# A change to a kernel

A Trainium2 kernel in Tile for eight cores. Each change is traced through the code before it is run; then its result is given, and at the end why.

## The inputs

The reference program's inputs, by name, type and shape, before any split over the cores:

~~~text
x: bfloat16 [2708, 512]
adj: bfloat16 [2708, 2708]
L1_gnn_Wks: bfloat16 [8, 512, 64]
L1_gnn_Wqs: bfloat16 [8, 512, 64]
L1_gnn_Wvs: bfloat16 [8, 512, 64]
L1_gnn_Wo: bfloat16 [8, 64, 512]
L2_gnn_W1: bfloat16 [512, 512]
L2_gnn_b1: bfloat16 [512]
L2_gnn_W3: bfloat16 [512, 512]
L2_gnn_b3: bfloat16 [512]
L2_gnn_Wf: bfloat16 [512, 512]
L2_gnn_bf: bfloat16 [512]
L3_gnn_W: bfloat16 [512, 512]
L3_gnn_b: bfloat16 [512]
~~~

## The kernel

This version passes the check below.

~~~python
from concourse import mybir
import concourse.bass as bass
from concourse.masks import make_identity
A = mybir.ActivationFunctionType
O = mybir.AluOpType
X = mybir.AxisListType
BF = mybir.dt.bfloat16
F32 = mybir.dt.float32
N = 2708
D = 512
T3 = 3
R = 339
NC = 8
P = 115
QO = (0, 112, 224)
QW = (112, 112, 115)
NB = 22
TB = ((0, 7), (7, 14), (14, 22))
CP = 352
NE = 5
W2 = NC * CP
RP = 340
GRP = [list(range(8))]
ET = mybir.EngineType
SUM_MIN, SUM_MAX = 1e-30, 1e30
SYNC = mybir.DependencyInfo(mybir.DependencyClass.Sync, mybir.DependencyReason.DATA)
def input_shard_spec():
    return {}
def kernel(tc, ins, outs):
    with tc.sbuf_pool(name="sb", bufs=1) as sb, tc.psum_pool(name="ps", bufs=2) as pp:
        with tc.manual_schedule(engines={ET.PE, ET.Activation, ET.DVE, ET.Pool}):
            good, redo = body(tc, ins, outs, sb, pp)
        with tc.If(good < 128):
            redo()
def body(tc, ins, outs, sb, pp):
    nc = tc.nc
    out = outs[0]
    x, adj = ins["x"], ins["adj"]
    pid_s = nc.sync.partition_id()
    start_s = nc.sync.snap((pid_s >> 1) * 677 + (pid_s % 2) * 338).with_bounds(min_val=0, max_val=N - R)
    pid_v = nc.vector.partition_id()
    xo = sb.tile([P, T3, D], BF, name="xo")
    adjn = sb.tile([P, T3, W2], BF, name="adjn", tag="big")
    def cols(t):
        return slice(QO[t], QO[t] + QW[t])
    def zero_pads(flat):
        v = flat.rearrange("p (k c) -> p k c", c=2 * CP)
        nc.gpsimd.memset(v[:, :, R : CP + 1], 0.0)
        nc.gpsimd.memset(v[:, :, CP + R : 2 * CP], 0.0)
    def load_adj(dst, t):
        rows = adj[bass.ds(start_s + QO[t], P), :].rearrange("p (k c) -> p k c", k=4)
        dst = dst.rearrange("p (k c) -> p k c", k=4)
        nc.sync.dma_start(out=dst[:, :, 0:R], in_=rows[:, :, 0:R])
        nc.sync.dma_start(out=dst[:, :, CP + 1 : CP + R], in_=rows[:, :, R : 2 * R - 1])
    xr = x[bass.ds(start_s, P), :]
    nc.sync.dma_start(out=xo[:], in_=bass.AP(xr.tensor, xr.offset, [[D, P], [112 * D, T3], [1, D]], runtime_checks=xr.runtime_checks))
    for t in range(T3):
        zero_pads(adjn[:, t, :])
    for t in range(T3):
        load_adj(adjn[:, t, :], t)
    ones = sb.tile([128, 512], BF, name="ones")
    nc.vector.memset(ones[:], 1.0)
    ident = sb.tile([128, 128], BF, name="ident")
    make_identity(nc, ident[:])
    mhalf = sb.tile([P, 8], F32, name="mhalf")
    nc.vector.memset(mhalf[:], -0.5)
    act0 = sb.tile([P, 8], F32, name="act0")
    HW = 4 * P
    emall = sb.tile([128, NE, 2 * HW + 16], BF, name="em")
    em = [emall[:, i, :] for i in range(NE)]
    for m in em:
        nc.vector.memset(m, 0.0)
    vx = [sb.tile([128, 4, 132], BF, name=f"vx{q}") for q in range(T3)]
    kT = sb.tile([128, T3, 4, 128], BF, name="kT")
    rec = sb.tile([P, T3, NC], F32, name="rec")
    rdeg0 = sb.tile([P, T3], F32, name="rdeg0")
    nc.gpsimd.memset(rec[:], 1.0)
    nc.gpsimd.memset(rdeg0[:], 1.0)
    for v in vx:
        nc.gpsimd.memset(v[:], 1.0)
    nc.gpsimd.memset(kT[:, 2], 0.0)
    nc.scalar.activation(act0[:], mhalf[:], A.Exp)
    def s_tile():
        return pp.tile([128, 2, 512], F32, name="s_ps", tag="s")
    def m_tile(k, shape=None, dt=F32):
        return pp.tile(shape or [128, 512], dt, name=f"m{k}_ps", tag=f"m{k}", bufs=1)
    def c_tile(shape=None, dt=F32):
        return pp.tile(shape or [128, 512], dt, name="c_ps", tag="c")
    warm = m_tile(0)
    def keep_warm(n, first=False):
        for i in range(n):
            nc.tensor.matmul(warm[:, 8:512], ones[:, 0:128], ones[:, 0:504], start=first and i == 0, stop=True, skip_group_check=True)
    keep_warm(14, True)
    h = [sb.tile([128, D], BF, name=f"h{q}") for q in range(T3)]
    nc.gpsimd.memset(h[2][96:128, :], 0.0)
    mv = sb.tile([P, T3, 2], F32, name="mv")
    rstd = sb.tile([P, T3, 2], F32, name="rstd")
    def ln_stats(src, t):
        w = QW[t]
        st = sb.tile([P, 6], F32, name="st", tag="st", bufs=3)
        nc.vector.bn_stats(st[:w], src[:w, t, :])
        nc.vector.bn_aggr(mv[:w, t, :], st[:w])
        nc.gpsimd.tensor_scalar(mv[:w, t, 1:2], mv[:w, t, 1:2], 1e-5, None, O.add)
        nc.gpsimd.tensor_tensor(rstd[:w, t, 0:1], mv[:w, t, 1:2], mhalf[:w, 0:1], O.pow)
        nc.gpsimd.tensor_scalar(rstd[:w, t, 1:2], mv[:w, t, 0:1], rstd[:w, t, 0:1], -1.0, O.mult, O.mult)
    def ln_act(src, t):
        w = QW[t]
        return nc.scalar.activation(h[t][:w], src[:w, t, :], A.Relu, bias=rstd[:w, t, 1:2], scale=rstd[:w, t, 0:1])
    def send(cc, k, dst, src, repeat="R p f -> S p R f"):
        inc = cc.remote_dma_broadcast_einops(dst, src, remote_sem=cc.sems[k], repeat=repeat)
        cc.wait_inc(cc.sems[k], inc, acquire=[dst])
    ROWS = "R b i f -> S (R i) b f"
    def nrows(q):
        return 16 * (TB[q][1] - TB[q][0])
    def send_rows(cc, q, dst, halves=(2,)):
        b0, b1 = TB[q]
        cuts = (b0, b0 + 4, b1) if q in halves else (b0, b1)
        for i in range(len(cuts) - 1):
            rows = h[q][16 * (cuts[i] - b0) : 16 * (cuts[i + 1] - b0), :]
            send(cc, q + i, dst[:, cuts[i] : cuts[i + 1], :], rows.rearrange_multi_partition("(b i) f -> b i f", i=16), ROWS)
    g1 = sb.tile([128, NB, D], BF, name="g1")
    g2 = sb.tile([128, NC * T3 * 528], BF, name="g2")
    vall = g2[:, 0 : NB * 528].rearrange("p (b c) -> p b c", b=NB)
    g2y = vall[:, :, 0:D]
    g2o = g2[:].rearrange("p (r t f) -> p r t f", r=NC, t=T3)
    maskn = sb.tile([128, T3, W2], BF, name="maskn")
    incT = sb.tile([128, NB, RP], BF, name="incT")
    adjT = sb.tile([128, NB, RP], BF, name="adjT")
    cnt = sb.tile([P, T3], F32, name="cnt")
    sv = sb.tile([P, T3], F32, name="sv")
    dsv = sb.tile([P, T3, P], BF, name="dsv")
    def count(t):
        nc.vector.tensor_scalar(maskn[:P, t, :], adjp[:, t, :], 0.0, 0.0, O.is_gt, O.add, accum_out=cnt[:, t : t + 1])
        nc.gpsimd.tensor_scalar(sv[:, t : t + 1], cnt[:, t : t + 1], 1e-24, None, O.max)
        nc.gpsimd.tensor_tensor(sv[:, t : t + 1], sv[:, t : t + 1], mhalf[:, 0:1], O.pow)
    def diag_s(t):
        nc.vector.tensor_scalar(dsv[:, t, :], ident[:P, :P], sv[:, t : t + 1], None, O.mult)
    adjp = sb.tile([P, T3, W2], BF, name="adjp", tag="late")
    def perm(t):
        nc.vector.tensor_copy(adjp[:, t, :].rearrange("p (b r i) -> p b r i", b=NB, r=NC), adjn[:, t, :].rearrange("p (r b i) -> p b r i", b=NB, r=NC))
    def key_block(rows, b):
        return rows[:, 128 * b : 128 * b + 128]
    slots = {}
    def tr_evict(k, dstT, eng):
        q, g = k // 3, k % 3
        tl = slots[k]
        cp = nc.scalar.copy if eng == "A" else nc.vector.tensor_copy
        w = QW[q]
        if g < 2:
            d = dstT[:, 8 * g : 8 * g + 8, cols(q)].rearrange("p (a b) c -> p a b c", a=2)
            cp(d, tl[:, :, 0 : 4 * w].rearrange("p a (b c) -> p a b c", b=4))
        else:
            for a, n in ((0, 4), (1, 2)):
                b0 = 8 * g + 4 * a
                cp(dstT[:, b0 : b0 + n, cols(q)], tl[a][:, 0 : n * w].rearrange("p (b c) -> p b c", b=n))
    def tr_mm(k, with_mask):
        q, g = k // 3, k % 3
        tl = slots[k]
        w = QW[q]
        for i in range(8 if g < 2 else 6):
            bank = tl[:, i // 4, :] if g < 2 else tl[i // 4]
            o = bank[:, (i % 4) * w : (i % 4 + 1) * w]
            if with_mask:
                nc.tensor.matmul(o, key_block(maskn[:w, q, :], 8 * g + i), dsv[:w, q, :w], start=False, stop=True, skip_group_check=True)
            else:
                nc.tensor.matmul(o, key_block(adjp[:w, q, :], 8 * g + i), ident[:w, :w], start=(i % 4 == 0), stop=True, skip_group_check=True)
    def tr_adj(k, eng):
        slots[k] = s_tile() if k % 3 < 2 else [c_tile(), c_tile()]
        tr_mm(k, False)
        tr_evict(k, adjT, eng)
    def tr_inc(k, eng):
        tr_mm(k, True)
        tr_evict(k, incT, eng)
    x1 = sb.tile([P, T3, D], F32, name="x1")
    rs = sb.tile([P, T3], F32, name="rs")
    svb = sb.tile([P, T3], BF, name="svb")
    def row_sum(t):
        scratch = emall[:P].rearrange("p n c -> p (n c)")[:, 0:W2]
        nc.scalar.activation(scratch, adjp[:, t, :], A.Copy, accum_out=rs[:, t : t + 1])
    def row_degree(t):
        nc.gpsimd.tensor_scalar(svb[:, t : t + 1], sv[:, t : t + 1], 1.0, None, O.mult)
        nc.gpsimd.tensor_scalar(sv[:, t : t + 1], svb[:, t : t + 1], 1.0, None, O.mult)
        nc.gpsimd.tensor_scalar(rdeg0[:, t : t + 1], cnt[:, t : t + 1], sv[:, t : t + 1], rs[:, t : t + 1], O.mult, O.add)
    def startup(first_h):
        lasts.append(first_h(0))
        perm(0)
        count(0)
        tr_adj(0, "A")
        tr_adj(1, "A")
        lasts.append(first_h(1))
        keep_warm(6)
        perm(1)
        diag_s(0)
        tr_inc(0, "A")
        count(1)
        tr_adj(2, "D")
        lasts.append(first_h(2))
        tr_inc(1, "A")
        perm(2)
        diag_s(1)
        tr_adj(3, "A")
        tr_inc(2, "D")
    lasts = []
    with tc.collective(replica_groups=GRP, shared_outs=[g1[:]], sems=3) as cc:
        for t in range(T3):
            ln_stats(xo, t)
        def first_h(t):
            a = ln_act(xo, t)
            send_rows(cc, t, g1, ())
            return a
        startup(first_h)
    def wdma(out_, in_, after):
        d = nc.sync.dma_start(out=out_, in_=in_)
        tc.add_manual_dep(d.ins, after.ins.name, SYNC, reason="loads behind the gathers")
    def load_wh(name, ap):
        w = sb.tile([128, 4, NC, 64], BF, name=name)
        for c in range(4):
            wdma(w[:, c], ap[:, c * 128 : (c + 1) * 128, :].rearrange("h p k -> p h k"), last_h)
        return w
    last_h = lasts[-1]
    wk = load_wh("wk", ins["L1_gnn_Wks"])
    wq = load_wh("wq", ins["L1_gnn_Wqs"])
    wv = load_wh("wv", ins["L1_gnn_Wvs"])
    def late_weights(after):
        bvec = sb.tile([128, 2, 4], BF, name="bvec")
        brow = sb.tile([1, 2, D], BF, name="brow")
        b13 = sb.tile([128, 2, 4], F32, name="b13")
        ws = []
        aps = (
            ("wo", ins["L1_gnn_Wo"].rearrange("h k f -> (h k) f")),
            ("w1", ins["L2_gnn_W1"]), ("w3", ins["L2_gnn_W3"]), ("wf", ins["L2_gnn_Wf"]), ("wl", ins["L3_gnn_W"]),
        )
        late = sb.tile([128, len(aps), 4, D], BF, name="late", tag="late")
        for i, (name, ap) in enumerate(aps):
            w = late[:, i]
            wdma(w, ap.rearrange("(c p) f -> p c f", p=128), after)
            ws.append(w)
            if i == 0:
                wdma(bvec[:, 0, :], ins["L2_gnn_b1"].rearrange("(c p) -> p c", p=128), after)
                wdma(bvec[:, 1, :], ins["L2_gnn_b3"].rearrange("(c p) -> p c", p=128), after)
                wdma(brow[:, 0, :], ins["L2_gnn_bf"].rearrange("(o f) -> o f", o=1), after)
                wdma(brow[:, 1, :], ins["L3_gnn_b"].rearrange("(o f) -> o f", o=1), after)
        return ws, bvec, brow, b13
    mrow = sb.tile([P, T3], F32, name="mrow")
    dm = sb.tile([P, T3, P], BF, name="dm")
    dz = sb.tile([128, RP], BF, name="dz")
    id16 = sb.tile([128, 16], BF, name="id16")
    mb = sb.tile([128, RP], BF, name="mb")
    zb = sb.tile([128, RP], BF, name="zb")
    f0 = sb.tile([P, W2 // 2], BF, name="f0", tag="e0", bufs=1)
    f1 = sb.tile([P, T3, W2 // 4], BF, name="f1", tag="th", bufs=1)
    def tie_rows(part):
        hw = W2 // 4
        if part < 3:
            nc.vector.tensor_tensor(f0[:], adjp[:, part, 0 : W2 // 2], adjp[:, part, W2 // 2 :], O.max)
            nc.vector.tensor_tensor(f1[:, part, :], f0[:, 0:hw], f0[:, hw:], O.max)
        else:
            nc.vector.tensor_tensor(f1[:, :, 0:352], f1[:, :, 0:352], f1[:, :, 352:704], O.max)
            nc.vector.tensor_tensor(f1[:, :, 0:176], f1[:, :, 0:176], f1[:, :, 176:352], O.max)
            nc.vector.tensor_reduce(mrow[:], f1[:, :, 0:176], X.X, O.max)
            nc.vector.tensor_scalar(mrow[:], mrow[:], 1.0, None, O.max)
            nc.vector.tensor_copy(id16[:], ident[:, bass.ds(nc.vector.snap(pid_v * 16), 16)])
    def tie_diag():
        for t in range(T3):
            nc.vector.tensor_scalar(dm[:, t, :], ident[:P, :P], mrow[:, t : t + 1], None, O.mult)
    def tie_bcast():
        pm = m_tile(0)
        for t in range(T3):
            nc.tensor.matmul(pm[:, cols(t)], ones[: QW[t], 0:128], dm[: QW[t], t, : QW[t]], start=(t == 0), stop=True, skip_group_check=True)
        nc.vector.tensor_copy(mb[:, 0:R], pm[:, :R])
        nc.vector.tensor_scalar(zb[:, 0:R], mb[:, 0:R], 1.0, None, O.is_equal)
        nc.vector.tensor_tensor(
            dz[:, 0:336].rearrange("p (b i) -> p b i", i=16), zb[:, 0:336].rearrange("p (b i) -> p b i", i=16), id16[:].unsqueeze(1).to_broadcast([128, 21, 16]), O.mult
        )
        nc.vector.tensor_tensor(dz[:, 336:R], zb[:, 336:R], id16[:, 0:3], O.mult)
    flatm = maskn[:].rearrange("p t f -> p (t f)")
    tT = [flatm[:, NB * QO[q] : NB * (QO[q] + QW[q])].rearrange("p (b c) -> p b c", b=NB) for q in range(T3)]
    def tie_mask(q, t):
        w, (b0, b1) = QW[q], TB[t]
        nc.vector.tensor_tensor(
            tT[q][:, b0:b1], adjT[:, b0:b1, cols(q)], mb[:, cols(q)].unsqueeze(1).to_broadcast([128, b1 - b0, w]), O.is_equal
        )
        if t == q:
            base = NB * QO[q] + b0 * w
            blk = flatm[:, base : base + 7 * (w + 16)].rearrange("p (b c) -> p b c", b=7)[:, :, 0:16]
            nc.vector.tensor_tensor(blk, blk, dz[:, QO[q] : QO[q] + 112].rearrange("p (b i) -> p b i", i=16), O.max)
            if q == 2:
                blk = tT[q][:, NB - 1, 112:115]
                nc.vector.tensor_tensor(blk, blk, dz[:, 336:R], O.max)
    qT = sb.tile([128, T3, 4, P], BF, name="qT")
    kall = sb.tile([128, T3, 4, NC * 128], BF, name="kall", tag="big")
    def rows_T(src, w, k):
        pt = m_tile(k, [128, 4, 256], BF)
        hT = sb.tile([128, 4, P], BF, name="hT", tag="hT", bufs=2)
        for c in range(4):
            nc.tensor.matmul(pt[:, c, 0:w], src[:, c * 128 : (c + 1) * 128], ident[:w, :w], is_transpose=True, start=True, stop=True)
        nc.vector.tensor_copy(hT[:, :, 0:w], pt[:, :, 0:w])
        return hT[:, :, 0:w]
    def l0_part(ps, q, a, b):
        for i in range(a, b):
            nc.tensor.matmul(ps[: QW[q], :], incT[:, i, cols(q)], g1[:, i, :], start=(i == 0), stop=(i == NB - 1))
    x1_keep = nc.dram_tensor("x1_keep", [P, T3, D], F32).ap()
    def l0_fin(ps, q):
        w = QW[q]
        nc.vector.reciprocal(rdeg0[:w, q : q + 1], rdeg0[:w, q : q + 1])
        nc.vector.scalar_tensor_tensor(x1[:w, q, :], ps[:w, :], rdeg0[:w, q : q + 1], xo[:w, q, :], O.mult, O.add)
        nc.sync.dma_start(out=x1_keep[:w, q, :], in_=x1[:w, q, :])
        ln_stats(x1, q)
    def proj_T(w, hT, k, done, cuts=(1,)):
        pk = m_tile(k)
        n = hT.shape[2]
        for j in range(4):
            for c in range(4):
                nc.tensor.matmul(
                    pk[:, j * n : (j + 1) * n], w[:, c, 2 * j : 2 * j + 2, :].rearrange("p h k -> p (h k)"), hT[:, c, :],
                    start=(c == 0 and j == 0), stop=(c == 3), skip_group_check=True,
                )
            if j in cuts:
                yield
        done(pk[:, 0 : 4 * n].rearrange("p (j q) -> p j q", j=4))
        yield
    def project(cc, q, ks, with_z=True):
        w = QW[q]
        hT = rows_T(h[q][:w], w, ks[0])
        yield
        def k_done(pk):
            n = nrows(q)
            kv = kT[:, q, :, 0:n].rearrange("p j (i b) -> p j b i", i=16)
            nc.vector.tensor_copy(kv[:, :, 0:7], pk[:, :, 0:112].rearrange("p j (b i) -> p j b i", b=7))
            if w > 112:
                nc.vector.tensor_copy(kv[:, :, 7, 0 : w - 112], pk[:, :, 112:w])
            send(cc, 2 * q, kall[:, q, :, 0 : NC * n].rearrange("p j (r c) -> p j r c", r=NC), kT[:, q, :, 0:n], "R p j f -> S p j R f")
        yield from proj_T(wk, hT, ks[1], k_done)
        pv = m_tile(ks[2])
        for c in range(4):
            nc.tensor.matmul(pv[:w, :], hT[:, c, :], wv[:, c].rearrange("p h k -> p (h k)"), start=(c == 0), stop=(c == 3))
            if c == 1:
                yield
        nc.vector.tensor_copy(
            vx[q][:w, :, 0:130].rearrange("p j (h k) -> p j h k", h=2)[:, :, :, 0:64],
            pv[:w, :].rearrange("p (j h k) -> p j h k", j=4, h=2),
        )
        send(cc, 2 * q + 1, vall[:, TB[q][0] : TB[q][1], :], vx[q][: nrows(q)].rearrange("p j c -> p (j c)").rearrange_multi_partition("(b i) f -> b i f", i=16), ROWS)
        yield
        def q_done(pq):
            if not with_z:
                nc.vector.tensor_copy(qT[:, q, :, 0:w], pq)
                return
            nc.vector.tensor_tensor(qT[:, q, :, 0:w], pq, zb[:, cols(q)].unsqueeze(1).to_broadcast([128, 4, w]), O.mult)
        yield from proj_T(wq, hT, ks[3], q_done, (0, 1, 2) if q else (1,))
    def run(g, n):
        for _ in range(n):
            next(g)
    SEGS = ((0, (0, 1)), (1, (0, 1, 2)), (0, (2,)), (2, (0, 1, 2)))
    units = [(q, t, j, hf, g) for g, (q, ts) in enumerate(SEGS) for t in ts for j in range(4) for hf in range(2)]
    sps, accs = {}, {}
    def unit(u):
        q, t, j, hf, _ = units[u]
        b0, b1 = TB[t]
        return q, t, j, range(b0 + 4 * hf, min(b0 + 4 * hf + 4, b1)), QW[q]
    def qk(u):
        if u >= len(units):
            return
        q, t, j, blocks, w = unit(u)
        sp = sps[u] = s_tile()
        for i, b in enumerate(blocks):
            b0, b1 = TB[t]
            nb = b1 - b0
            for hh in range(2):
                nc.tensor.matmul(
                    sp[:, hh, i * w : (i + 1) * w],
                    kall[hh * 64 : hh * 64 + 64, t, j, b - b0 : b - b0 + 127 * nb + 1 : nb], qT[hh * 64 : hh * 64 + 64, q, j, 0:w],
                    start=(i == 0), stop=True, skip_group_check=True,
                )
    def soft(u):
        q, t, j, blocks, w = unit(u)
        n = len(blocks) * w
        e = sb.tile([128, 2 * HW], BF, name="e", tag="e", bufs=3)
        ev = e[:, 0 : 2 * n].rearrange("p (a b) -> p a b", a=2)
        m = em[u % NE]
        a = nc.scalar.activation(ev, sps.pop(u)[:, :, 0:n], A.Exp, scale=0.125)
        mask = tT[q][:, blocks[0] : blocks[-1] + 1, :].rearrange("p r c -> p (r c)").unsqueeze(1).to_broadcast([128, 2, n])
        nc.vector.tensor_tensor(m[:, 0 : 2 * n].rearrange("p (a b) -> p a b", a=2), ev, mask, O.mult)
        return a
    def av(u):
        q, t, j, blocks, w = unit(u)
        g = units[u][4]
        if g not in accs:
            accs[g] = [c_tile(), c_tile()]
        first, last = TB[SEGS[g][1][0]][0], TB[SEGS[g][1][-1]][1] - 1
        for hh in range(2):
            a = accs[g][(2 * j + hh) // 4]
            col = ((2 * j + hh) % 4) * 65
            for i, b in enumerate(blocks):
                c0 = (hh * len(blocks) + i) * w
                nc.tensor.matmul(
                    a[:, col : col + 65], em[u % NE][:, c0 : c0 + 128], vall[:, b, j * 132 + hh * 65 : j * 132 + hh * 65 + 65],
                    start=(col == 0 and b == first), stop=(b == last), skip_group_check=True,
                )
    spill = sb.tile([P, NC, 65], F32, name="spill", tag="e0", bufs=1)
    def put_aside(g):
        w = QW[SEGS[g][0]]
        for i in range(2):
            nc.vector.tensor_copy(spill[:w, 4 * i : 4 * i + 4].rearrange("p h k -> p (h k)"), accs[g][i][:w, 0:260])
    def attn_out(cc, q, acc, on_act, aside=False):
        w = QW[q]
        oq = sb.tile([P, NC, 64], BF, name="oq", tag="oq", bufs=1)
        for i in range(2):
            v = acc[i][:w, 0:260].rearrange("p (h k) -> p h k", h=4)
            if aside:
                sp = spill[:w, 4 * i : 4 * i + 4]
                nc.vector.tensor_tensor(sp, sp, v, O.add)
                v = sp
            r = rec[:w, q, 4 * i : 4 * i + 4]
            nc.vector.reciprocal(r, v[:, :, 64])
            nc.vector.tensor_tensor(oq[:w, 4 * i : 4 * i + 4], v[:, :, 0:64], r.unsqueeze(2).to_broadcast([w, 4, 64]), O.mult)
        spread = 0 if on_act else 1
        yield
        for _ in range(spread):
            yield
        oT = rows_T(oq[:w].rearrange("p h k -> p (h k)"), w, 0)
        yield
        for _ in range(spread):
            yield
        po = m_tile(1)
        for j in range(4):
            nc.tensor.matmul(po[:w, :], oT[:, j, :], wo[:, j, :], start=(j == 0), stop=(j == 3))
            if j == 1 and spread:
                yield
        for _ in range(spread):
            yield
        nc.vector.tensor_tensor(x1[:w, q, :], po[:w, :], x1[:w, q, :], O.add)
        for _ in range(2 * spread):
            yield
        ln_stats(x1, q)
        for _ in range(2 * spread):
            yield
        if on_act:
            ln_act(x1, q)
        else:
            hp = sb.tile([P, D], BF, name="hp", tag="hp", bufs=1)
            nc.vector.tensor_scalar(hp[:w], x1[:w, q, :], rstd[:w, q, 0:1], rstd[:w, q, 1:2], O.mult, O.add)
            yield
            nc.vector.tensor_scalar(h[q][:w], hp[:w], 0.0, None, O.max)
        if cc is not None:
            send_rows(cc, q, g1)
    def step(u):
        a = soft(u)
        qk(u + 2)
        if u > 0:
            av(u - 1)
        return a
    ORDER = [(0, 0), (1, 0), (2, 0), (0, 1), (0, 2), (1, 1), (1, 2), (2, 1), (2, 2)]
    HEAD = 4
    class Agg:
        def __init__(self, gsrc, aT, live, order=ORDER, head=HEAD):
            self.gsrc, self.aT, self.live = gsrc, aT, live
            two, one = s_tile(), s_tile()
            self.acc = [b[:, 0 : 4 * w].rearrange("p (f c) -> p f c", f=4) for b, w in zip((two[:, 0, :], one[:, 0, :], two[:, 1, :]), QW)]
            self.tail = order[head:]
            self.blocks(order[:head], None)
        def rest(self, chain, pre=()):
            self.live = list(pre)
            self.blocks(self.tail, chain)
            return self.live
        def blocks(self, order, chain):
            for q, t in order:
                for half in range(2):
                    b0, b1 = TB[t]
                    for b in range(b0, b0 + 4) if half == 0 else range(b0 + 4, b1):
                        for f in range(4):
                            nc.tensor.matmul(
                                self.acc[q][:, f, :], self.gsrc[:, b, f * 128 : (f + 1) * 128], self.aT[:, b, cols(q)],
                                start=(f == 0 and b == 0), stop=(b == NB - 1), skip_group_check=True,
                            )
                    for g in self.live:
                        next(g, None)
                if t == 2:
                    self.live.append(chain(q, self.acc[q]))
                    next(self.live[-1])
            if chain is None:
                drain(self.live)
    def drain(live):
        for _ in range(12):
            for g in live:
                next(g, None)
    acc0 = m_tile(1)
    count(2)
    l0_part(acc0, 0, 0, 4)
    tr_adj(4, "A")
    l0_part(acc0, 0, 4, 7)
    tr_inc(3, "A")
    tie_rows(0)
    diag_s(2)
    tr_adj(5, "D")
    tr_inc(4, "A")
    row_sum(0)
    row_degree(0)
    l0_part(acc0, 0, 7, 14)
    tie_rows(1)
    tr_inc(5, "D")
    tr_adj(6, "A")
    l0_part(acc0, 0, 14, 22)
    tr_adj(7, "A")
    l0_fin(acc0, 0)
    tie_rows(2)
    acc1 = m_tile(1)
    l0_part(acc1, 1, 0, 7)
    ln_act(x1, 0)
    tr_inc(6, "A")
    row_sum(1)
    tie_rows(3)
    tie_diag()
    row_degree(1)
    with tc.collective(replica_groups=GRP, shared_outs=[kall[:], g2[:]], sems=6) as cc:
        pr0 = project(cc, 0, (0, 0, 0, 0))
        run(pr0, 1)
        l0_part(acc1, 1, 7, 11)
        run(pr0, 2)
        l0_part(acc1, 1, 11, 14)
        run(pr0, 2)
        tr_inc(7, "A")
        tr_adj(8, "A")
        row_sum(2)
        tie_bcast()
        l0_part(acc1, 1, 14, 17)
        run(pr0, 2)
        l0_part(acc1, 1, 17, 22)
        tr_inc(8, "A")
        l0_fin(acc1, 1)
        tie_mask(0, 0)
        row_degree(2)
        qk(0)
        qk(1)
        acc2 = m_tile(1)
        pr1 = project(cc, 1, (0, 0, 0, 0))
        pr2 = project(cc, 2, (0, 1, 0, 1))
        done = 0
        for u in range(6):
            step(u)
            if u == 2:
                ln_act(x1, 1)
            l0_part(acc2, 2, 2 * u, 2 * u + 2)
            if u >= 3:
                run(pr1, (1, 2, 2)[u - 3])
            if u == 4:
                tie_mask(0, 1)
        l0_part(acc2, 2, 12, 17)
        run(pr1, 2)
        l0_part(acc2, 2, 17, 22)
        l0_fin(acc2, 2)
        run(pr1, 2)
        for u in range(6, 16):
            step(u)
            if u == 7:
                ln_act(x1, 2)
                tie_mask(1, 0)
            if u in (9, 10, 11, 12, 13):
                run(pr2, 1)
    with tc.collective(replica_groups=GRP, shared_outs=[g1[:]], sems=4) as cc:
        hooks = []
        for u in range(16, len(units)):
            a = step(u)
            if u == 16:
                put_aside(0)
            if u == 20:
                (wo, w1, w3, wf, wl), bvec, brow, b13 = late_weights(a)
            if u == 40:
                hooks.append(attn_out(cc, 1, accs[1], False))
            if u == 48:
                hooks.append(attn_out(cc, 0, accs[2], False, True))
            for g in hooks:
                next(g, None)
            if u in (34, 35, 37, 38):
                run(pr2, 1)
            if u in (19, 26, 33, 42, 50, 58):
                tie_mask(*{19: (1, 1), 26: (1, 2), 33: (0, 2), 42: (2, 0), 50: (2, 1), 58: (2, 2)}[u])
            if u == 47:
                nc.vector.tensor_copy(b13[:], bvec[:])
        av(len(units) - 1)
        last = attn_out(cc, 2, accs[3], True)
        next(last)
        ag = Agg(g1, adjT, [last])
    def ev4(tgt, bias=None):
        g = sb.tile([128, 4, P], BF, name="gT", tag="gT", bufs=2)
        g = g[:, :, 0 : tgt.shape[2]]
        if bias is None:
            nc.vector.tensor_copy(g[:, 0:2, :], tgt[:, 0:2, :])
            nc.scalar.copy(g[:, 2:4, :], tgt[:, 2:4, :])
            return g
        for f in range(4):
            if f % 2:
                nc.scalar.activation(g[:, f, :], tgt[:, f, :], A.Relu, bias=b13[:, bias, f : f + 1])
            else:
                nc.vector.tensor_scalar(g[:, f, :], tgt[:, f, :], b13[:, bias, f : f + 1], 0.0, O.add, O.max)
        return g
    def rows_mm(g, w, k, extra=()):
        py = m_tile(k)
        n, m = w.shape[2], g.shape[2]
        for c in range(4):
            nc.tensor.matmul(py[:m, 0:n], g[:, c, :], w[:, c, :], start=(c == 0), stop=(c == 3 and not extra))
        for i, (l, r) in enumerate(extra):
            nc.tensor.matmul(py[:m, 0:n], l[:, :m], r, start=False, stop=(i == len(extra) - 1))
        return py[:m, 0:n]
    ccol = sb.tile([128, NB + 1], F32, name="ccol")
    call = sb.tile([128, NC, NB + 1], F32, name="call")
    safe = sb.tile([P, 2, T3 * NC], F32, name="safe")
    safeb = sb.tile([128, 1], BF, name="safeb")
    nsafe = sb.tile([1, 1], mybir.dt.int32, name="nsafe")
    csum = sb.tile([128, NB], F32, name="csum")
    sel = sb.tile([128, 8, 16], F32, name="sel")
    blk8 = sb.tile([128, 8], F32, name="blk8")
    cown = sb.tile([P, NB], F32, name="cown")
    rdeg = sb.tile([P, T3], F32, name="rdeg")
    flg = sb.tile([128, 2], F32, name="flg")
    dup = sb.tile([128, 1], F32, name="dup")
    bb = sb.tile([P, D], BF, name="bb")
    cdr = sb.tile([P, T3], F32, name="cdr")
    nc.gpsimd.memset(flg[:, 0:1], 0.0)
    nc.gpsimd.memset(flg[:, 1:2], -1.0)
    nc.gpsimd.memset(rdeg[:], 1.0)
    nc.gpsimd.memset(ccol[:, NB : NB + 1], 1.0)
    def mask_step(i):
        for m in range(3 * i, min(3 * i + 3, NB)):
            nc.vector.tensor_scalar(incT[:, m, 0:R], adjT[:, m, 0:R], 0.0, 0.0, O.not_equal, O.add, accum_out=ccol[:, m : m + 1])
    rsum = flatm[:, 0 : 11 * R]
    def degrees():
        for i in range(8):
            mask_step(i)
            yield
        nc.vector.tensor_copy(dup[:], flg[:, bass.ds(nc.vector.snap(pid_v % 2), 1)])
        nc.vector.scalar_tensor_tensor(ccol[:, 0:NB], incT[:, :, 0], dup[:], ccol[:, 0:NB], O.mult, O.add)
        flat = rec[:].rearrange("p q h -> p (q h)")
        nc.vector.tensor_scalar(safe[:, 0, :], flat, SUM_MIN, None, O.is_ge)
        nc.vector.tensor_scalar(safe[:, 1, :], flat, SUM_MAX, None, O.is_le)
        nc.vector.tensor_reduce(ccol[:P, NB : NB + 1], safe[:].rearrange("p a b -> p (a b)"), X.X, O.min)
        t1 = rsum[:].rearrange("p (m c) -> p m c", m=11)
        for i, (a, b) in enumerate(((0, 3), (3, 6), (6, 9), (9, 11))):
            nc.vector.tensor_tensor(t1[:, a:b], incT[:, a:b, 0:R], incT[:, 11 + a : 11 + b, 0:R], O.add)
            if i % 2:
                yield
        nc.vector.tensor_tensor(t1[:, 0:5], t1[:, 0:5], t1[:, 5:10], O.add)
        nc.vector.tensor_tensor(t1[:, 0], t1[:, 0], t1[:, 10], O.add)
        yield
        nc.vector.tensor_tensor(t1[:, 0:2], t1[:, 0:2], t1[:, 2:4], O.add)
        nc.vector.tensor_tensor(t1[:, 0], t1[:, 0], t1[:, 1], O.add)
        nc.vector.tensor_tensor(t1[:, 0], t1[:, 0], t1[:, 4], O.add)
        yield
        nc.vector.tensor_copy(sel[:], id16[:].unsqueeze(1).to_broadcast([128, 8, 16]))
        nc.vector.tensor_reduce(blk8[:], ident[:].rearrange("p (b i) -> p b i", i=16), X.X, O.add)
        yield
    def phase1(ag, pre=()):
        with tc.collective(replica_groups=GRP, shared_outs=[g2[:]], sems=4) as cc:
            def conv1(q, tgt):
                g = ev4(tgt)
                w = QW[q]
                yield
                ph = c_tile()
                for f in range(4):
                    for c in range(4):
                        nc.tensor.matmul(ph[:, f * w : (f + 1) * w], w1[:, c, f * 128 : (f + 1) * 128], g[:, c, :], start=(c == 0 and f == 0), stop=(c == 3), skip_group_check=True)
                hr = ev4(ph[:, 0 : 4 * w].rearrange("p (f c) -> p f c", f=4), 0)
                yield
                py = rows_mm(hr, w3, q % 2)
                nc.scalar.copy(h[q][:w], py)
                send_rows(cc, q, g2y)
            return Agg(g2y, adjT, ag.rest(conv1, pre))
    def scales():
        own = sb.tile([P, 1], F32, name="own")
        pr = c_tile()
        nc.tensor.matmul(pr[:P, :], ones[0:1, :P], brow[:, 1, :], start=True, stop=True)
        nc.vector.tensor_copy(bb[:], pr[:P, :])
        yield
        pr = c_tile()
        for q in range(T3):
            nc.tensor.matmul(pr[:P, q : q + 1], rsum[:, QO[q] : QO[q] + P], ones[:, 0:1], start=(q == 0), stop=True, skip_group_check=True)
        yield
        nc.vector.tensor_reduce(csum[:], call[:, :, 0:NB].rearrange("p r m -> p m r"), X.X, O.add)
        nc.vector.tensor_reduce(safeb[:], call[:, :, NB], X.X, O.min)
        yield
        pc = m_tile(0)
        nc.tensor.matmul(pc[:P, 0:NB], sel[:].rearrange("p b i -> p (b i)")[:, :P], csum[:], start=True, stop=True)
        yield
        nc.vector.memset(own[:], 0.0)
        nc.vector.tensor_scalar(own[0:1, :], dup[0:1, :], -1.0, None, O.mult)
        for q in range(T3):
            b0, b1 = TB[q]
            nc.vector.tensor_tensor(cown[:, b0:b1], pc[:P, b0:b1], blk8[:P, 0 : b1 - b0], O.mult)
        for q in range(T3):
            w = QW[q]
            nc.vector.tensor_reduce(rdeg[:w, q : q + 1], cown[:w, TB[q][0] : TB[q][1]], X.X, O.add)
        yield
        nc.vector.tensor_tensor(rdeg[:, 0:1], rdeg[:, 0:1], own[:], O.add)
        nc.vector.reciprocal(rdeg[:], rdeg[:])
        nc.vector.tensor_tensor(cdr[:], pr[:P, 0:T3], rdeg[:], O.mult)
        yield
        pn = m_tile(0)
        nc.tensor.matmul(pn[0:1, 0:1], safeb[:], ones[:, 0:1], start=True, stop=True)
        yield
        nc.vector.tensor_copy(nsafe[:], pn[0:1, 0:1])
    ag = phase1(ag, [degrees()])
    def phase2(ag, first):
        outs_ = [g1[:], call[:]] if first else [g1[:]]
        with tc.collective(replica_groups=GRP, shared_outs=outs_, sems=5 if first else 4) as cc:
            def conv2(q, tgt):
                g = ev4(tgt, 1)
                yield
                py = rows_mm(g, wf, q % 2, [(ones[0:1, :], brow[:, 0, :])])
                w = QW[q]
                th = sb.tile([P, D], F32, name="th", tag="th", bufs=1)
                nc.scalar.activation(th[:w], py, A.Tanh)
                nc.vector.tensor_tensor(x1[:w, q, :], x1[:w, q, :], th[:w], O.add)
                ln_stats(x1, q)
                yield
                yield
                yield
                yield
                ln_act(x1, q)
                send_rows(cc, q, g1)
            if first:
                send(cc, 4, call[:], ccol[:])
            return Agg(g1, incT, ag.rest(conv2) + ([scales()] if first else []), ORDER, 4)
    ag = phase2(ag, True)
    ov = out[:, :].rearrange("(k c) f -> c k f", k=4)
    def add_bias():
        for q in range(T3):
            w = QW[q]
            nc.vector.scalar_tensor_tensor(x1[:w, q, :], bb[:w], cdr[:w, q : q + 1], x1[:w, q, :], O.mult, O.add)
            yield
    def phase3(ag, pre):
        with tc.collective(replica_groups=GRP, shared_outs=[g2[:]], sems=6) as cc:
            def final(q, tgt):
                g = ev4(tgt)
                yield
                w = QW[q]
                for hf in range(2):
                    c = slice(hf * 256, hf * 256 + 256)
                    k = 2 * q + hf
                    py = rows_mm(g, wl[:, :, c], k % 2)
                    nc.vector.scalar_tensor_tensor(h[q][:w, c], py, rdeg[:w, q : q + 1], x1[:w, q, c], O.mult, O.add)
                    send(cc, k, g2o[:w, :, q, c], h[q][:w, c])
                    r0 = QO[q]
                    nc.sync.dma_start(out=ov[r0 : r0 + w, :, c], in_=g2o[:w, 0:8:2, q, c])
                    lo = 1 if q == 0 else 0
                    (nc.scalar if q == 2 else nc.sync).dma_start(out=ov[338 + r0 + lo : 338 + r0 + w, :, c], in_=g2o[lo:w, 1:8:2, q, c])
            drain(ag.rest(final, [pre]))
    phase3(ag, add_bias())
    good = nc.values_load(nsafe[0:1, 0:1], min_val=0, max_val=128)
    def redo():
        for q in range(T3):
            nc.sync.dma_start(out=x1[: QW[q], q, :], in_=x1_keep[: QW[q], q, :])
        with tc.collective(replica_groups=GRP, shared_outs=[kall[:], g2[:]], sems=6) as cc:
            for q in range(T3):
                ln_stats(x1, q)
                ln_act(x1, q)
                for _ in project(cc, q, (0, 1, 0, 1), with_z=False):
                    pass
        adq, ex = maskn[:P, 0, :], maskn[:P, 1, :]
        scr = g1[:P].rearrange("p b f -> p (b f)").bitcast(F32)
        bias, sc = scr[:, 0:W2], scr[:, W2 : 2 * W2]
        mx = sb.tile([P, 2], F32, name="mx")
        for q in range(T3):
            w = QW[q]
            exT = maskn[:, 2, 0 : NB * w].rearrange("p (b c) -> p b c", b=NB)
            zero_pads(adq)
            load_adj(adq, q)
            blk = adq[:w, bass.ds(nc.vector.snap(pid_v * CP + QO[q]), w)]
            nc.vector.tensor_tensor(blk, blk, ident[:w, :w], O.max)
            nc.vector.tensor_scalar(bias, adq, -1.0, 1e16, O.add, O.mult)
            accs[q] = [c_tile(), c_tile()]
            for hd in range(NC):
                j, hh = hd // 2, hd % 2
                for t in range(T3):
                    sp = s_tile()
                    n = nrows(t)
                    for a in range(2):
                        nc.tensor.matmul(
                            sp[:w, a, 0 : 4 * n], qT[hh * 64 : hh * 64 + 64, q, j, 0:w],
                            kall[hh * 64 : hh * 64 + 64, t, j, 4 * a * n : 4 * (a + 1) * n], start=True, stop=True,
                        )
                    for a in range(2):
                        for r in range(4):
                            c0 = (4 * a + r) * CP + QO[t]
                            v = [z[:w, c0 : c0 + n].rearrange("p (b i) -> p b i", i=16) for z in (sc, bias)]
                            s = sp[:w, a, r * n : (r + 1) * n].rearrange("p (i b) -> p b i", i=16)
                            nc.vector.scalar_tensor_tensor(v[0], s, 0.125, v[1], O.mult, O.add)
                nc.vector.tensor_reduce(mx[:w, 0:1], sc[:w], X.X, O.max)
                nc.vector.tensor_scalar(mx[:w, 1:2], mx[:w, 0:1], -1.0, None, O.mult)
                nc.scalar.activation(
                    ex[:w].rearrange("p (b r i) -> p r b i", b=NB, r=NC), sc[:w].rearrange("p (r b i) -> p r b i", b=NB, r=NC), A.Exp, bias=mx[:w, 1:2]
                )
                for g in range(3):
                    pt = m_tile(g % 2, [128, 8, 128], BF)
                    nb = min(8, NB - 8 * g)
                    for i in range(nb):
                        nc.tensor.matmul(pt[:, i, 0:w], key_block(ex[:w], 8 * g + i), ident[:w, :w], is_transpose=True, start=True, stop=True)
                    nc.vector.tensor_copy(exT[:, 8 * g : 8 * g + nb, :], pt[:, 0:nb, 0:w])
                col = (hd % 4) * 65
                for b in range(NB):
                    nc.tensor.matmul(
                        accs[q][hd // 4][:w, col : col + 65], exT[:, b, :], vall[:, b, j * 132 + hh * 65 : j * 132 + hh * 65 + 65],
                        start=(hd % 4 == 0 and b == 0), stop=(b == NB - 1), skip_group_check=True,
                    )
            for _ in attn_out(None, q, accs[q], True):
                pass
        with tc.collective(replica_groups=GRP, shared_outs=[g1[:]], sems=3) as cc:
            for q in range(T3):
                send_rows(cc, q, g1, ())
        ag = phase1(Agg(g1, adjT, []))
        ag = phase2(ag, False)
        phase3(ag, add_bias())
    return good, redo
~~~

## The check

Each version is built for the chip and then run in the instruction-level simulator with its race detector on. The run must end, and the outputs must be finite and agree with the reference within bounds. A version can fail by a data race, a semaphore race, a deadlock, NaN or inf, wrong values, a read of memory that it has not written, or a refusal by the build. The simulator fills memory that was never written with NaN and refuses most reads of bytes that still belong to an earlier tile. Tile gives a tile its slot at its first write; tiles of one tag take their slots in the order in which the code first writes them, while other ready work may be reordered; a deadlock over slots is found when the kernel is built.

## Change 1, to the kernel above

~~~diff
--- before.py
+++ after.py
@@ -509,52 +509,56 @@
     ln_act(x1, 0)
     tr_inc(6, "A")
     row_sum(1)
-    tie_rows(3)
-    tie_diag()
     row_degree(1)
     with tc.collective(replica_groups=GRP, shared_outs=[kall[:], g2[:]], sems=6) as cc:
         pr0 = project(cc, 0, (0, 0, 0, 0))
         run(pr0, 1)
+        row_sum(2)
         l0_part(acc1, 1, 7, 11)
         run(pr0, 2)
+        tie_rows(3)
+        tie_diag()
         l0_part(acc1, 1, 11, 14)
+        run(pr0, 2)
+        row_degree(2)
+        l0_part(acc1, 1, 14, 18)
+        tie_bcast()
+        l0_part(acc1, 1, 18, 22)
+        l0_fin(acc1, 1)
         run(pr0, 2)
         tr_inc(7, "A")
         tr_adj(8, "A")
-        row_sum(2)
-        tie_bcast()
-        l0_part(acc1, 1, 14, 17)
-        run(pr0, 2)
-        l0_part(acc1, 1, 17, 22)
-        tr_inc(8, "A")
-        l0_fin(acc1, 1)
+        qk(0)
         tie_mask(0, 0)
-        row_degree(2)
-        qk(0)
-        qk(1)
         acc2 = m_tile(1)
         pr1 = project(cc, 1, (0, 0, 0, 0))
         pr2 = project(cc, 2, (0, 1, 0, 1))
-        done = 0
+        tr_inc(8, "A")
+        qk(1)
+        l0_part(acc2, 2, 0, 4)
         for u in range(6):
             step(u)
+            if u == 0:
+                ln_act(x1, 1)
+                l0_part(acc2, 2, 4, 6)
+            if u == 1:
+                run(pr1, 1)
             if u == 2:
-                ln_act(x1, 1)
-            l0_part(acc2, 2, 2 * u, 2 * u + 2)
-            if u >= 3:
-                run(pr1, (1, 2, 2)[u - 3])
-            if u == 4:
+                run(pr1, 2)
+            if u == 3:
+                run(pr1, 2)
                 tie_mask(0, 1)
-        l0_part(acc2, 2, 12, 17)
+        l0_part(acc2, 2, 6, 14)
         run(pr1, 2)
-        l0_part(acc2, 2, 17, 22)
+        l0_part(acc2, 2, 14, 22)
         l0_fin(acc2, 2)
         run(pr1, 2)
         for u in range(6, 16):
             step(u)
             if u == 7:
+                tie_mask(1, 0)
+            if u == 8:
                 ln_act(x1, 2)
-                tie_mask(1, 0)
             if u in (9, 10, 11, 12, 13):
                 run(pr2, 1)
     with tc.collective(replica_groups=GRP, shared_outs=[g1[:]], sems=4) as cc:
~~~

### Trace

1. Hunk by hunk (all one hunk, read downwards).
- `tie_rows(3)` and `tie_diag()` move from before the collective to after the third `pr0` trip (f1, mrow, id16, dm).
- `row_sum(2)` moves up to just after `run(pr0, 1)` (emall scratch, rs); `row_degree(2)` moves up (sv, svb, rdeg0).
- `tie_bcast()` now sits between `l0_part(acc1, 1, 14, 18)` and `(18, 22)` (bank m0, mb, zb, dz).
- `l0_fin(acc1, 1)` moves ahead of the last `run(pr0, 2)`, `tr_inc(7)` and `tr_adj(8)` (bank m1).
- `qk(0)` goes before `tie_mask(0, 0)`; `tr_inc(8)` and `qk(1)` go after `acc2` is named (tags s and c).
- `done = 0` goes.
- The `acc2` parts, `ln_act(x1, 1)`, the `pr1` trips, `tie_mask(0, 1)`, `tie_mask(1, 0)` and `ln_act(x1, 2)` get new places.

2. `pr0` trips. `project` for q=0 yields after rows_T (1), wk at j=1 (2), k_done and send (3), wv at c=1 (4), V send (5), wq at j=1 (6), q_done (7). The new calls are 1+2+2+2 = 7, so `qT[:, 0]` is written on trip 7, before `qk(0)`. The K send is on trip 3 and the V send on trip 5, as needed.

3. Is zb written before q_done reads it? q_done does `zb[:, cols(q)]` on trip 7. `tie_bcast()` stands after trip 5 and before trip 6, and writes `zb[:, 0:R]` on DVE. It reads `dm`, which `tie_diag` writes after trip 3, from `mrow`, which `tie_rows(3)` writes just before. f1 comes from parts 0 to 2, all earlier. id16 is read by the dz product after `tie_rows(3)` wrote it. That chain is complete.

4. Bank m0 (one buffer). Sequence of tiles: rows_T, wk pk, pv, then pm of `tie_bcast`, then wq pk. pv is last read by the `vx` copy on trip 5; pm is first written after that. pm is last read by `nc.vector.tensor_copy(mb[:, 0:R], pm[:, :R])`; the wq pk is first written on trip 6. If `tie_bcast` fell between trips 6 and 7 the slot would lock; it does not.

5. Bank m1 (one buffer). acc1 receives blocks 0–6 before the collective, then 7–10, 11–13, 14–17, 18–21: all 22, with stop at 21. `l0_fin(acc1, 1)` reads it, and only then is acc2 written. acc2 receives 0–3, 4–5, 6–13, 14–21: also 22, start at 0 and stop at 21. Its reader `l0_fin(acc2, 2)` precedes the first `pr2` trip at u=9, whose ks `(0, 1, 0, 1)` needs m1 at its second entry. pr1 uses only m0.

6. Do the acc2 parts read incT before it is filled? They read `incT[:, i, cols(2)]`: blocks 0–7 from k=6, 8–15 from k=7, 16–21 from k=8. `tr_inc(6)` is before the collective, `tr_inc(7)` before `qk(0)`, `tr_inc(8)` before `l0_part(acc2, 2, 0, 4)`. acc1's q=1 columns came from k=3..5, earlier still.

7. Tag s (two buffers). The first writes run k=6, k=7, qk(0), qk(1). k=6 is freed by the eviction of `tr_inc(6)`, k=7 by that of `tr_inc(7)`; both stand before `qk(0)`. `qk(2)` in step(0) follows soft(0), which reads and releases the first. No cycle here.

8. Tag c (two buffers). `tr_adj(8)` takes both and `tr_inc(8)` is their last use. The next takers are `accs[0]` in `av(0)`, called from step(1). `tr_inc(8)` is before the loop, so its Act eviction is ahead of soft(0) in Act order. Free in time.

9. Question: does `qk(0)`, now between `tr_adj(8)` and `tr_inc(8)`, spoil the open accumulation? `tr_inc` adds with `start=False` onto bits set by `tr_adj`. The Trainium skill's PSUM page says a first matmul clears bits only over its own 2 KiB bank. qk(0) starts in an s tile's two banks, not the c banks. The same holds for k=7, open while l0_part, pr0 and tie_bcast start groups in m0 and m1. The sums survive.

10. Question: does `tie_mask(0, 0)` overwrite mask bytes that `tr_inc(8)` still needs? tT aliases maskn. tT[0] blocks 0–6 are flat columns 0 to 783; the diagonal view writes within the same range. `tr_inc(8)` reads `maskn[:w, 2, :]` blocks 16–21, flat 5632+2048 = 7680 to 8447. Disjoint. `tie_mask(0, 1)` covers 784–1567, and `tie_mask(1, 0)` 2464–3247; both touch only rows 0 and 1 of maskn, whose readers (k=0..5) came earlier.

11. Mask readiness: units 0–7 are (q0, t0), 8–15 are (q0, t1), 16–39 q1. `tie_mask(0, 0)` precedes soft(0); `tie_mask(0, 1)` at u=3 precedes soft(8); `tie_mask(1, 0)` at u=7 precedes soft(16). mb and dz are ready from step 3.

12. `row_sum(2)` writes finite adj data into emall columns 0–2815 on Act. The first other user is soft(0) on DVE, later, and the overlap is a tracked write-after-write. Its input adjp row 2 comes from `perm(2)`. adjp is also read by `tr_adj(8)`, well before `late` takes its slot at u=20. `row_degree(2)` follows `row_sum(2)` and rewrites sv column 2 after `diag_s(2)` has read it; `l0_fin(acc2, 2)` reads rdeg0 later.

13. pr1: cuts are (1,) for wk and (0, 1, 2) for wq, so 9 trips. The calls are 1 (u=1), 2 (u=2), 2 (u=3), 2, 2 = 9. `rows_T(h[1])` at u=1 follows `ln_act(x1, 1)` at u=0, whose statistics come from `l0_fin(acc1, 1)`. qT[:, 1] is first read by qk(16), called at step(14); trip 9 is before step(6). kall t=1 is first read by qk(8) at step(6); its send is trip 3, at u=2.

14. pr2: trips run at u=9..13, and the first of them reads h[2]. `ln_act(x1, 2)` is at u=8, after `l0_fin(acc2, 2)`. `done` is read nowhere; in proj_T the name is a parameter.

15. Can cores wait on each other? qk(0) needs every core's K send of trip 3. On each core that trip depends on h[0], wk and PE work ahead of it, none of which needs a later remote arrival. av(0) needs V of trip 5, likewise earlier. The code that places `wait_inc` is not printed, but the order of sends is K0, V0, K1, V1, K2, V2 with sems 2q and 2q+1, as before.

16. Could ln_act's new early write of h[1] meet its startup send? `send` names h[1] rows as its source, and Tile tracks write-after-read.

17. Weighing: every moved read has its writer before it, each single-buffer bank has its last reader ahead of the next first write, and trip counts match. The riskiest new arrangement is `qk(0)` and `tie_mask(0, 0)` inside the open k=8 transpose; separate banks and the 7680 offset close it, and `tr_inc(8)` ahead of `l0_part(acc2, 2, 0, 4)` closes the read of incT. The forecast is that the version passes.

Verdict before the run: it passes the check (chance of passing: 91 in 100).

### Result

The version passed the check.

## Why change 1 passed

A near version produced NaN or inf:

~~~text
concourse.bass_interp.WorkerFailure: Worker process crashed during simulation: 2 (exit code 1), 3 (exit code 1), 4 (exit code 1), 5 (exit code 1), 6 (exit code 1), 7 (exit code 1), 8 (exit code 1)
Worker 2 raised bass_rust.NonfiniteError: rec_141 has 384 nonfinite elements, 1.3392857142857142%
(The other workers' errors are in this exception's `raised`, and on stderr.)
~~~

From that version to this one:

~~~diff
--- before.py
+++ after.py
@@ -514,4 +514,5 @@
         pr0 = project(cc, 0, (0, 0, 0, 0))
         run(pr0, 1)
+        row_sum(2)
         l0_part(acc1, 1, 7, 11)
         run(pr0, 2)
@@ -520,4 +521,5 @@
         l0_part(acc1, 1, 11, 14)
         run(pr0, 2)
+        row_degree(2)
         l0_part(acc1, 1, 14, 18)
         tie_bcast()
@@ -542,6 +544,4 @@
             if u == 1:
                 run(pr1, 1)
-                row_sum(2)
-                row_degree(2)
             if u == 2:
                 run(pr1, 2)
~~~

The easiest place to break is the scratch of `row_sum(2)`. It writes `emall[:P]`, columns 0 to 2815. Each `em` slot is 2 * 460 + 16 = 936 columns, so the write covers `em[0]`, `em[1]`, `em[2]` and eight columns of `em[3]`. Those slots hold the masked weights between `soft(u)` and `av(u)`. Here `row_sum(2)` stands right after `run(pr0, 1)`, before any `soft`, so each slot is rewritten before its `av` reads it. Later slack columns hold finite adjacency values and reach only accumulator rows past `w`, which no copy reads.

The near version ran it at `u == 1`. By then `step(1)` had written `em[1]` by `soft(1)`, and `av(1)` comes only in `step(2)`. Tile orders the accesses correctly, so nothing races, but `av(1)` multiplies adjacency values for heads 0 and 1 of row block 0.

The message fits: 384 / 1.3393 % is 28672 = 112 * 4 * 64, the size of `r` broadcast in `attn_out` with w = 112. 384 = 6 * 64, so six reciprocals, plausibly three rows by two heads. Likely those rows kept no neighbour, their sum became 0 and its reciprocal infinite; the message does not print the sums. The rule comes from the code: scratch must not overlap live `em` slots. Moving `row_degree(2)` touches `svb`, `sv` and `rdeg0`, not `rec`.

On a chip. No chip run of this version is shown, and a pass in the simulator leaves that open.

The trace in hindsight. Step 12 decided it: `row_sum(2)` comes before `soft(0)`. It did not say what would break otherwise: a slot written by `soft` and still awaiting its `av`. Step 17 named `qk(0)` and `tie_mask(0, 0)` as the riskiest, not this scratch.
False in step 12: "The first other user is soft(0)"; the DVE `memset` loop over `em` and `row_sum(0)` and `row_sum(1)` use those bytes earlier. False in step 15: "The code that places `wait_inc` is not printed"; `send` prints `cc.wait_inc(cc.sems[k], inc, acquire=[dst])`.
The pass settles, for the build, the slot order of tags s and c and, for the simulator, the cross-core waits left open in step 15.

To carry over. When a change moves an instruction whose real output is its accumulator, check where its discarded main output lands, and that no slot of that buffer is between its write and its read at the new place.
